# A change to a kernel

A Trainium2 kernel in Tile. Each change is traced through the code before it is run; then its result is given, and at the end why.

## The kernel

This version passes the check below.

~~~python
import math
from functools import partial
from contextlib import ExitStack
import numpy as np
import concourse.bass as bass
import concourse.tile as tile
from concourse import mybir
from concourse.masks import make_identity
from concourse._compat import with_exitstack
F32 = mybir.dt.float32
BF16 = mybir.dt.bfloat16
U8 = mybir.dt.uint8
U32 = mybir.dt.uint32
I32 = mybir.dt.int32
AF = mybir.ActivationFunctionType
ALU = mybir.AluOpType
AX = mybir.AxisListType
PSUM = bass.MemoryType.PSUM
P = 128
EPS = 1e-5
NEG = -1e30
TAKEN = -3e38
MAGIC = 12582912.0
PI_IN = 3.1415925
C1 = 6.28125
C2 = 2.0 * math.pi - C1
NA, NCC = 16, 32
DC = 32
def bc(ap, axis, n):
    ap = ap.unsqueeze(axis)
    shape = list(ap.shape)
    shape[axis] = n
    return ap.broadcast_to(shape)
@with_exitstack
def tile_kernel(ctx: ExitStack, tc: tile.TileContext, a: dict, out: bass.AP):
    nc = tc.nc
    x, cx = a["x"], a["ctx_768"]
    B, T, D = x.shape
    G, DV = cx.shape[1:]
    H, DH = 4, 32
    KTOP = 32
    HID = a["L0_xattn_W1"].shape[1]
    NST = a["L0_xattn_A_re"].shape[1]
    NE, _, NI = a["L0_ffn_rt_gate"].shape
    NT, NG, DK = T // P, G // P, DV // 2
    ND, NH, NIC, NF = D // P, HID // P, NI // P, T // P
    NFFT = 2 * T
    SCALE = 1.0 / float(np.sqrt(np.float32(DH)))
    const = ctx.enter_context(tc.tile_pool(name="const", bufs=1))
    wpool = ctx.enter_context(tc.tile_pool(name="wpool", bufs=5))
    pa = ctx.enter_context(tc.tile_pool(name="pa", bufs=1))
    pk = ctx.enter_context(tc.tile_pool(name="pk", bufs=2))
    pr = ctx.enter_context(tc.tile_pool(name="pr", bufs=1))
    ps_sc = ctx.enter_context(tc.tile_pool(name="ps_sc", bufs=1, space=PSUM))
    ps_ac = ctx.enter_context(tc.tile_pool(name="ps_ac", bufs=1, space=PSUM))
    ps_mm = ctx.enter_context(tc.tile_pool(name="ps_mm", bufs=4, space=PSUM))
    ctx.enter_context(nc.allow_non_contiguous_dma(reason="small vectors"))
    V, S, GP, TE = nc.vector, nc.scalar, nc.gpsimd, nc.tensor
    def bank(name):
        return ps_mm.tile([P, 512], F32, tag="mm", name=name)
    ident = const.tile([P, P], F32, name="ident")
    make_identity(nc, ident)
    ones = const.tile([P, P], F32, name="ones")
    V.memset(ones, 1.0)
    ones16 = const.tile([P, P], BF16, name="ones16")
    V.memset(ones16, 1.0)
    mhalf = const.tile([P, NT], F32, name="mhalf")
    V.memset(mhalf, -0.5)
    alt = const.tile([P, 1], F32, name="alt")
    altrow = const.tile([1, P], F32, name="altrow")
    nc.sync.dma_start(altrow, a["alt"].rearrange("(o p) -> o p", o=1))
    nc.sync.dma_start(alt, a["alt"].rearrange("(p o) -> p o", o=1))
    def load_x(b):
        t = pk.tile([P, NT, D], F32, tag="x", name=f"x{b}")
        nc.sync.dma_start(t, x[b].rearrange("(c p) d -> p c d", p=P))
        return t
    def load_ctx(b):
        t = pa.tile([P, NG, DV], F32, tag="cx", name=f"cx{b}")
        nc.sync.dma_start(t, cx[b].rearrange("(c p) d -> p c d", p=P))
        m = pa.tile([P, G], U8, tag="vm8", name=f"vm8_{b}")
        nc.scalar.dma_start(m, a["mask_BxS2_bf1"][b : b + 1, :].broadcast_to([P, G]))
        return t, m
    x_next, ctx_next = load_x(0), load_ctx(0)
    wq = const.tile([P, ND, P], F32, name="wq")
    nc.sync.dma_start(wq, a["L0_xattn_Wq"].rearrange("(c p) n -> p c n", p=P))
    wk = const.tile([DK, 2, P], F32, name="wk")
    nc.sync.dma_start(wk, a["L0_xattn_Wk"].rearrange("(c p) n -> p c n", p=DK))
    wv = const.tile([DK, 2, D], F32, name="wv")
    nc.sync.dma_start(wv, a["L0_xattn_Wv"].rearrange("(c p) n -> p c n", p=DK))
    tm8 = const.tile([B * NT, P], U8, name="tm8")
    nc.sync.dma_start(tm8, a["mask_BxS_bf1"].rearrange("b (c p) -> (b c) p", p=P))
    tmf = const.tile([B * NT, P], F32, name="tmf")
    V.tensor_copy(tmf, tm8)
    tmask = const.tile([P, B * NT], F32, name="tmask")
    pt = bank("pt_tm")
    TE.transpose(pt[:, : B * NT], tmf, ident[: B * NT, : B * NT])
    V.tensor_copy(tmask, pt[:, : B * NT])
    ftab = const.tile([P, NF, 2, T], F32, name="ftab")
    wfi = const.tile([P, ND, 2 * D], F32, name="wfi")
    wfo = const.tile([P, ND, 2 * D], F32, name="wfo")
    rows = const.tile([P, 2 * D], F32, name="rows")
    gate = const.tile([P, ND, NE], F32, name="gate")
    gin = const.tile([P, D], F32, name="gin")
    bin_ = const.tile([P, D], F32, name="bin_")
    gout = const.tile([P, D], F32, name="gout")
    bout = const.tile([P, D], F32, name="bout")
    gff = const.tile([P, ND], F32, name="gff")
    bff = const.tile([P, ND], F32, name="bff")
    b1 = const.tile([P, NH], F32, name="b1")
    scal = const.tile([P, 3], F32, name="scal")
    iota8 = const.tile([P, NE], F32, name="iota8")
    kr = const.tile([P, NF, D], F32, name="kr")
    ki = const.tile([P, NF, D], F32, name="ki")
    kn = const.tile([1, D], F32, name="kn")
    def row(v, n):
        return v.rearrange("(o d) -> o d", o=1).broadcast_to([n, v.shape[0]])
    def ln_stats(src, name):
        st = pk.tile([P, NT, 6], F32, tag="lnst", name=f"st_{name}")
        mv = pk.tile([P, NT, 2], F32, tag="lnmv", name=f"mv_{name}")
        rs = pk.tile([P, NT], F32, tag="lnrs", name=f"rs_{name}")
        for t in range(NT):
            V.bn_stats(st[:, t, :], src[:, t, :])
            V.bn_aggr(mv[:, t, :], st[:, t, :])
        GP.tensor_scalar(rs, mv[:, :, 1], EPS, None, ALU.add)
        GP.tensor_tensor(rs, rs, mhalf, ALU.pow)
        return mv, rs
    def normalise(dst, src, mv, rs):
        for t in range(NT):
            V.tensor_scalar(dst[:, t, :], src[:, t, :], mv[:, t, 0:1], rs[:, t : t + 1],
                            ALU.subtract, ALU.mult)
    def transposed(src, tag, name, g=None, b=None):
        t_ = pr.tile([P, ND, T], F32, tag=tag, name=name)
        for c in range(ND):
            p_ = bank(f"{name}_p{c}")
            for t in range(NT):
                TE.transpose(p_[:, t * P : (t + 1) * P], src[:, t, c * P : (c + 1) * P], ident)
            if g is None:
                S.copy(t_[:, c, :], p_)
            else:
                S.activation(t_[:, c, :], p_, AF.Identity, bias=b[:, c : c + 1], scale=g[:, c : c + 1])
        return t_
    def setup():
        q = nc.scalar
        us = pr.tile([P, 8, D], F32, tag="yf", name="us")
        raws = pr.tile([P, 4, D], F32, tag="xe", name="raws")
        ats = pr.tile([P, 4, D], F32, tag="hT", name="ats")
        dds = pk.tile([P, 4, D], F32, tag="xr", name="dds")
        ld = us[:, 6, :]
        q.dma_start(ld, row(a["L0_xattn_log_dt"], P))
        for i, n in enumerate(("A_re", "A_im", "C_re", "C_im")):
            r = raws[:, i, :].rearrange("p (c h n) -> p c h n", c=ND, h=2)
            for h in range(2):
                q.dma_start(r[:, :, h, :], a["L0_xattn_" + n].rearrange("(c p) n -> p c n", p=P))
        q.dma_start(scal[:, 0:1], row(a["L0_xattn_mod_gate"], P))
        q.dma_start(scal[:, 1:2], row(a["g_xattn"], P))
        q.dma_start(scal[:, 2:3], row(a["g_ffn"], P))
        q.dma_start(wfi, a["L0_xattn_W_film_in"].rearrange("(c p) n -> p c n", p=P))
        q.dma_start(rows[0:1, :], row(a["L0_xattn_b_film_in"], 1))
        q.dma_start(rows[32:33, :], row(a["L0_xattn_b_film_out"], 1))
        q.dma_start(rows[64:65, :D], row(a["L0_xattn_b2"], 1))
        q.dma_start(gin, row(a["L0_xattn_g_norm_in"], P))
        q.dma_start(bin_, row(a["L0_xattn_b_norm_in"], P))
        nc.sync.dma_start(ftab, a["ftab"].rearrange("(c p) r f -> p c r f", p=P))
        q.dma_start(wfo, a["L0_xattn_W_film_out"].rearrange("(c p) n -> p c n", p=P))
        q.dma_start(gout, row(a["L0_xattn_g_norm_out"], P))
        q.dma_start(bout, row(a["L0_xattn_b_norm_out"], P))
        q.dma_start(gff, a["L0_xattn_g_ffn"].rearrange("(c p) -> p c", p=P))
        q.dma_start(bff, a["L0_xattn_b_ffn"].rearrange("(c p) -> p c", p=P))
        q.dma_start(b1, a["L0_xattn_b1"].rearrange("(c p) -> p c", p=P))
        q.dma_start(gate, a["L0_ffn_gate_w"].rearrange("(c p) e -> p c e", p=P))
        dskip = const.tile([1, D], F32, name="dskip")
        q.dma_start(dskip, row(a["L0_xattn_D_skip"], 1))
        yield
        io = const.tile([P, NCC], I32, name="io")
        GP.iota(io, pattern=[[1, NCC]], base=0, channel_multiplier=0)
        ioc = const.tile([P, NCC], F32, name="ioc")
        GP.tensor_copy(ioc, io)
        ioa = const.tile([P, NA], F32, name="ioa")
        GP.tensor_scalar(ioa, ioc[:, :NA], float(NCC), None, ALU.mult)
        GP.tensor_copy(iota8, ioc[:, :NE])
        S.activation(scal[:, 1:3], scal[:, 1:3], AF.Tanh)
        for w in (wfi, wfo):
            GP.tensor_scalar(w, w, scal[:, 0:1], None, ALU.mult)
        for r0 in (0, 32):
            V.tensor_scalar(rows[r0 : r0 + 1, :D], rows[r0 : r0 + 1, :D],
                            scal[r0 : r0 + 1, 0:1], 1.0, ALU.mult, ALU.add)
            V.tensor_scalar(rows[r0 : r0 + 1, D:], rows[r0 : r0 + 1, D:],
                            scal[r0 : r0 + 1, 0:1], None, ALU.mult)
        for t_ in (gout, bout):
            GP.tensor_scalar(t_, t_, scal[:, 1:2], None, ALU.mult)
        yield
        kx, rx, px, dt = (us[:, i, :] for i in range(4))
        V.tensor_scalar(kx, ld, 1.0 / math.log(2.0), MAGIC, ALU.mult, ALU.add)
        V.tensor_scalar(kx, kx, MAGIC, None, ALU.subtract)
        V.tensor_scalar(kx, kx, -126.0, 127.0, ALU.max, ALU.min)
        V.scalar_tensor_tensor(rx, kx, -0.693359375, ld, ALU.mult, ALU.add)
        V.scalar_tensor_tensor(rx, kx, 2.12194440e-4, rx, ALU.mult, ALU.add)
        V.tensor_scalar(px, rx, 1.0 / 5040, None, ALU.mult)
        for k in (720, 120, 24, 6, 2, 1):
            V.scalar_tensor_tensor(px, px, 1.0 / k, rx, ALU.add, ALU.mult)
        two = us[:, 4, :]
        V.tensor_scalar(two.bitcast(I32), kx, 127.0, 8388608.0, ALU.add, ALU.mult)
        V.scalar_tensor_tensor(dt, px, 1.0, two, ALU.add, ALU.mult)
        yield
        at = {}
        for i, n in enumerate(("A_re", "A_im", "C_re", "C_im")):
            p_ = bank("p_" + n)
            for c in range(ND):
                TE.transpose(p_[:, c * P : (c + 1) * P],
                             raws[:, i, c * P : (c + 1) * P], ident)
            t_ = ats[:, i, :]
            S.copy(t_, p_[:, :D])
            at[n] = t_
        ar, ai, cr, ci = (at[n] for n in ("A_re", "A_im", "C_re", "C_im"))
        dr, di, uu, vv = (dds[:, i, :] for i in range(4))
        V.tensor_mul(dr, ar, dt)
        V.tensor_mul(di, ai, dt)
        def reduced(r, th, k):
            V.tensor_scalar(k, th, 1.0 / (2.0 * math.pi), MAGIC, ALU.mult, ALU.add)
            V.tensor_scalar(k, k, MAGIC, None, ALU.subtract)
            V.scalar_tensor_tensor(r, k, -C1, th, ALU.mult, ALU.add)
            V.scalar_tensor_tensor(r, k, -C2, r, ALU.mult, ALU.add)
            V.tensor_scalar(r, r, PI_IN, -PI_IN, ALU.min, ALU.max)
        def small(tag):
            return us[:, int(tag[1]), :]
        th, e1, w0 = small("u0"), small("u1"), small("u2")
        S.activation(th, dr, AF.Tanh, scale=0.5)
        V.tensor_scalar(w0, th, -1.0, 1.0, ALU.mult, ALU.add)
        V.reciprocal(w0, w0)
        V.scalar_tensor_tensor(e1, th, 2.0, w0, ALU.mult, ALU.mult)
        rd, sb, hs = small("u3"), small("u4"), small("u5")
        reduced(rd, di, w0)
        S.activation(sb, rd, AF.Sin)
        S.activation(hs, rd, AF.Sin, scale=0.5)
        V.scalar_tensor_tensor(hs, hs, -2.0, hs, ALU.mult, ALU.mult)
        er, ei = small("u2"), small("u0")
        V.scalar_tensor_tensor(er, hs, 1.0, e1, ALU.add, ALU.mult)
        V.tensor_add(er, er, hs)
        V.scalar_tensor_tensor(ei, e1, 1.0, sb, ALU.add, ALU.mult)
        xr, xi, w1 = small("u3"), small("u4"), small("u1")
        V.tensor_mul(xr, cr, er)
        V.tensor_mul(w1, ci, ei)
        V.tensor_sub(xr, xr, w1)
        V.tensor_mul(xi, cr, ei)
        V.tensor_mul(w1, ci, er)
        V.tensor_add(xi, xi, w1)
        a2, w2 = small("u5"), small("u2")
        V.tensor_mul(a2, ar, ar)
        V.tensor_mul(w2, ai, ai)
        V.tensor_add(a2, a2, w2)
        V.reciprocal(a2, a2)
        dcr, dci = small("u0"), small("u1")
        V.tensor_mul(dcr, xr, ar)
        V.tensor_mul(w2, xi, ai)
        V.tensor_add(dcr, dcr, w2)
        V.tensor_mul(dcr, dcr, a2)
        V.tensor_mul(dci, xi, ar)
        V.tensor_mul(w2, xr, ai)
        V.tensor_sub(dci, dci, w2)
        V.tensor_mul(dci, dci, a2)
        lo, hi = slice(0, NST), slice(NST, 2 * NST)
        V.tensor_scalar(uu[lo], dcr[lo], 2.0, None, ALU.mult)
        V.tensor_scalar(uu[hi], dci[hi], -2.0, None, ALU.mult)
        V.tensor_scalar(vv[lo], dci[lo], -2.0, None, ALU.mult)
        V.tensor_scalar(vv[hi], dcr[hi], -2.0, None, ALU.mult)
        yield
        ktime = pr.tile([P, NF, D], F32, tag="xm", name="ktime")
        for s in range(D // DC):
            ds = slice(s * DC, (s + 1) * DC)
            def big(pool, tag, n, name):
                return pool.tile([P, DC * n], F32, tag=tag, name=f"{name}{s}").rearrange(
                    "p (d n) -> p d n", n=n)
            ta, tk, tp = big(pk, "ga", NA, "ta"), big(pk, "sg", NA, "tk"), big(pk, "t2", NA, "tp")
            V.tensor_mul(ta, bc(di[:, ds], 2, NA), bc(ioa, 1, DC))
            reduced(ta, ta, tk)
            S.activation(tk, ta, AF.Sin, scale=0.5)
            S.activation(ta, ta, AF.Sin)
            V.scalar_tensor_tensor(tk, tk, -2.0, tk, ALU.mult, ALU.mult)
            V.scalar_tensor_tensor(tk, tk, 1.0, bc(uu[:, ds], 2, NA), ALU.add, ALU.mult)
            GP.tensor_mul(ta, ta, bc(vv[:, ds], 2, NA))
            V.tensor_add(tk, tk, ta)
            GP.tensor_mul(tp, bc(dr[:, ds], 2, NA), bc(ioa, 1, DC))
            S.activation(tp, tp, AF.Exp)
            V.tensor_mul(tp, tp, tk)
            qa, qk, qq = big(pr, "xe", NCC, "qa"), big(pr, "hT", NCC, "qk"), big(pk, "xr", NCC, "qq")
            V.tensor_mul(qa, bc(di[:, ds], 2, NCC), bc(ioc, 1, DC))
            reduced(qa, qa, qk)
            S.activation(qk[lo], qa[lo], AF.Sin, scale=0.5)
            S.activation(qk[hi], qa[hi], AF.Sin)
            V.scalar_tensor_tensor(qk[lo], qk[lo], -2.0, qk[lo], ALU.mult, ALU.mult)
            V.tensor_scalar(qk[lo], qk[lo], 1.0, None, ALU.add)
            GP.tensor_mul(qq, bc(dr[:, ds], 2, NCC), bc(ioc, 1, DC))
            S.activation(qq, qq, AF.Exp)
            V.tensor_mul(qq, qq, qk)
            pz = bank(f"pz{s}")
            for d in range(DC):
                TE.matmul(pz[:NCC, d * NA : (d + 1) * NA], qq[:, d, :], tp[:, d, :],
                          start=True, stop=True)
            z = pz[:NCC].rearrange("p (d t j) -> p j t d", t=NF, j=NA // NF)
            for j in range(NA // NF):
                S.copy(ktime[j * NCC : (j + 1) * NCC, :, ds], z[:, j])
            yield
        V.tensor_add(ktime[0:1, 0, :], ktime[0:1, 0, :], dskip)
        cf = const.tile([P, NF], F32, name="cf")
        V.memset(cf, 2.0 / NFFT)
        V.memset(cf[0:1, 0:1], 1.0 / NFFT)
        for f in range(NF):
            pf = bank(f"pf{f}")
            for r in range(2):
                for t in range(NF):
                    TE.matmul(pf[:, r * D : (r + 1) * D], ftab[:, t, r, f * P : (f + 1) * P],
                              ktime[:, t, :], start=(t == 0), stop=(t == NF - 1))
            V.tensor_scalar(kr[:, f, :], pf[:, :D], cf[:, f : f + 1], None, ALU.mult)
            V.tensor_scalar(ki[:, f, :], pf[:, D:], cf[:, f : f + 1], None, ALU.mult)
        pn = bank("pn_k")
        for t in range(NF):
            TE.matmul(pn[0:1, :D], alt, ktime[:, t, :], start=(t == 0), stop=(t == NF - 1))
        V.tensor_scalar(kn, pn[0:1, :D], 1.0 / NFFT, None, ALU.mult)
        yield
    class St:
        pass
    def attention(b, s):
        nonlocal x_next, ctx_next
        s.x = x_next
        cxt, vm = ctx_next
        cT = pa.tile([DK, 2, G], F32, tag="cT", name=f"cT{b}")
        for k in range(2):
            for q in range(G // 512):
                p_ = bank(f"pc{b}_{k}_{q}")
                for i in range(4):
                    TE.transpose(p_[:DK, i * P : (i + 1) * P],
                                 cxt[:, q * 4 + i, k * DK : (k + 1) * DK], ident)
                S.copy(cT[:, k, q * 512 : (q + 1) * 512], p_[:DK])
        kT = pk.tile([P, G], F32, tag="kT", name=f"kT{b}")
        for q in range(G // 512):
            p_ = bank(f"pk{b}_{q}")
            for k in range(2):
                TE.matmul(p_, wk[:, k, :], cT[:, k, q * 512 : (q + 1) * 512],
                          start=(k == 0), stop=(k == 1))
            S.copy(kT[:, q * 512 : (q + 1) * 512], p_)
        s.xt = pk.tile([P, NT, D], F32, tag="xt", name=f"xt{b}")
        mu = pk.tile([P, NT], F32, tag="mu", name=f"mu{b}")
        va = pk.tile([P, NT], F32, tag="va", name=f"va{b}")
        V.tensor_reduce(mu, s.x, AX.X, ALU.add)
        GP.tensor_scalar(mu, mu, 1.0 / D, None, ALU.mult)
        for t in range(NT):
            V.tensor_scalar(s.xt[:, t, :], s.x[:, t, :], mu[:, t : t + 1], None, ALU.subtract)
            sq = pk.tile([P, D], F32, tag="cn", name=f"sq{b}_{t}")
            S.activation(sq, s.xt[:, t, :], AF.Square, accum_out=va[:, t : t + 1])
        GP.tensor_scalar(va, va, 1.0 / D, EPS, ALU.mult, ALU.add)
        GP.tensor_tensor(va, va, mhalf, ALU.pow)
        for t in range(NT):
            V.tensor_scalar(s.xt[:, t, :], s.xt[:, t, :], va[:, t : t + 1], None, ALU.mult)
        xT = pa.tile([P, ND, T], F32, tag="xT", name=f"xT{b}")
        for c in range(ND):
            p_ = bank(f"px{b}_{c}")
            for t in range(NT):
                TE.transpose(p_[:, t * P : (t + 1) * P], s.xt[:, t, c * P : (c + 1) * P], ident)
            S.copy(xT[:, c, :], p_)
        qT = pk.tile([P, T], F32, tag="qT", name=f"qT{b}")
        p_ = bank(f"pq{b}")
        for c in range(ND):
            TE.matmul(p_, wq[:, c, :], xT[:, c, :], start=(c == 0), stop=(c == ND - 1))
        S.copy(qT, p_)
        mb = pa.tile([P, G], BF16, tag="mb", name=f"mb{b}")
        V.tensor_scalar(mb, vm, -NEG, NEG, ALU.mult, ALU.add)
        nv = pk.tile([P, 2], F32, tag="nv", name=f"nv{b}")
        V.tensor_reduce(nv[:, 0:1], vm, AX.X, ALU.max)
        V.reciprocal(nv[:, 1:2], nv[:, 0:1])
        tw = pk.tile([P, NT], F32, tag="tw", name=f"tw{b}")
        V.tensor_mul(nv[:, 0:1], nv[:, 0:1], nv[:, 1:2])
        V.tensor_scalar(tw, tmask[:, b * NT : (b + 1) * NT], nv[:, 0:1], 1.0 / H,
                        ALU.mult, ALU.mult)
        v = pa.tile([P, NG, D], F32, tag="v", name=f"v{b}")
        for g2 in range(NG // 2):
            p_ = bank(f"pv{b}_{g2}")
            for i in range(2):
                g = 2 * g2 + i
                for k in range(2):
                    TE.matmul(p_[:, i * D : (i + 1) * D], cT[:, k, g * P : (g + 1) * P], wv[:, k, :],
                              start=(k == 0), stop=(k == 1))
            S.copy(v[:, 2 * g2 : 2 * g2 + 2, :].rearrange("p g d -> p (g d)"), p_)
        if b + 1 < B:
            ctx_next = load_ctx(b + 1)
        s.ct = pk.tile([P, ND, T], F32, tag="ct", name=f"ct{b}", bufs=1)
        yield
        for t in range(NT):
            acc = pk.tile([P, G], F32, tag="acc", name=f"acc{b}_{t}")
            for h in range(H):
                hp = slice(h * DH, (h + 1) * DH)
                h1 = slice(h * DH, h * DH + 1)
                n = f"{b}_{t}_{h}"
                pS = ps_sc.tile([P, G], F32, tag="sc", name="pS" + n)
                for q in range(G // 512):
                    qs = slice(q * 512, (q + 1) * 512)
                    TE.matmul(pS[:, qs], qT[hp, t * P : (t + 1) * P], kT[hp, qs],
                              start=True, stop=False)
                    TE.matmul(pS[:, qs], ones16[h1, :], mb[h1, qs], start=False, stop=True)
                sc = pk.tile([P, G], F32, tag="s", name="sc" + n)
                S.copy(sc, pS)
                wk_ = pk.tile([P, G], F32, tag="w", name="wk" + n)
                top = pk.tile([P, KTOP], F32, tag="top", name="top" + n)
                sm = pk.tile([P, 4], F32, tag="sm", name="sm" + n)
                for r in range(KTOP // 8):
                    src = sc if r == 0 else wk_
                    V.max(top[:, r * 8 : r * 8 + 8], src)
                    if r == 0:
                        GP.tensor_scalar(sm[:, 0:1], top[:, 0:1], -SCALE, None, ALU.mult)
                    V.match_replace(wk_, top[:, r * 8 : r * 8 + 8], src, TAKEN)
                S.activation(top, top, AF.Exp, bias=sm[:, 0:1], scale=SCALE, accum_out=sm[:, 1:2])
                S.activation(sc, sc, AF.Exp, bias=sm[:, 0:1], scale=SCALE)
                S.activation(wk_, wk_, AF.Exp, bias=sm[:, 0:1], scale=SCALE)
                GP.tensor_sub(sc, sc, wk_)
                V.reciprocal(sm[:, 2:3], sm[:, 1:2])
                GP.tensor_mul(sm[:, 3:4], sm[:, 2:3], tw[:, t : t + 1])
                if h == 0:
                    V.tensor_scalar(acc, sc, sm[:, 3:4], None, ALU.mult)
                else:
                    V.scalar_tensor_tensor(acc, sc, sm[:, 3:4], acc, ALU.mult, ALU.add)
                yield
            aT = pa.tile([P, NG, P], F32, tag="aT", name=f"aT{b}_{t}")
            for q in range(NG // 4):
                p_ = bank(f"pa{b}_{t}_{q}")
                for i in range(4):
                    g = 4 * q + i
                    TE.transpose(p_[:, i * P : (i + 1) * P], acc[:, g * P : (g + 1) * P], ident)
                S.copy(aT[:, 4 * q : 4 * q + 4, :].rearrange("p g t -> p (g t)"), p_)
            p_ = bank(f"pct{b}_{t}")
            for g in range(NG):
                TE.matmul(p_[:, :D], aT[:, g, :], v[:, g, :], start=(g == 0), stop=(g == NG - 1))
            cn = pk.tile([P, D], F32, tag="cn", name=f"cn{b}_{t}")
            S.copy(cn, p_[:, :D])
            p2 = bank(f"pcT{b}_{t}")
            for c in range(ND):
                TE.transpose(p2[:, c * P : (c + 1) * P], cn[:, c * P : (c + 1) * P], ident)
            S.copy(s.ct[:, :, t * P : (t + 1) * P],
                   p2[:, : ND * P].rearrange("p (c t) -> p c t", c=ND))
    def film(w, r0, s, t, name):
        p_ = bank(name)
        for c in range(ND):
            TE.matmul(p_, s.ct[:, c, t * P : (t + 1) * P], w[:, c, :], start=(c == 0), stop=False)
        TE.matmul(p_, ones[r0 : r0 + 1, :], rows[r0 : r0 + 1, :], start=False, stop=True)
        return p_
    def wtile(name, ap):
        t_ = wpool.tile([P, 1024], F32, tag="w", name=name)
        k = ap.shape[0] // P
        t3 = t_.rearrange("p (c n) -> p c n", c=k)
        nc.sync.dma_start(t3, ap.rearrange("(c p) n -> p c n", p=P))
        return t3
    def expert(e, b):
        names = ("gate", "up", "down")
        if e < 0:
            return [wtile(f"sh_{n}{b}", a["L0_ffn_sh_" + n]) for n in names]
        return [wtile(f"rt_{n}{b}_{e}", a["L0_ffn_rt_" + n][e]) for n in names]
    def add_to(acc, i, n, lhs, rhs):
        for t in range(NT):
            TE.matmul(acc[:, t, :], lhs(t), rhs, start=(i == 0 and t % 2 == 0),
                      stop=(i == n - 1), skip_group_check=True)
    def cols(ga, t):
        return ga[:, t * P : (t + 1) * P]
    def rest(b, s):
        w1 = [wtile(f"w1_{b}_{c}", a["L0_xattn_W1"][c * P : (c + 1) * P, :]) for c in range(ND)]
        w2 = [wtile(f"w2_{b}_{c}", a["L0_xattn_W2"][c * 512 : (c + 1) * 512, :]) for c in range(NH // 4)]
        mv, rs = ln_stats(s.xt, f"b{b}")
        xm = pr.tile([P, NT, D], F32, tag="xm", name=f"xm{b}")
        normalise(xm, s.xt, mv, rs)
        for t in range(NT):
            p_ = film(wfi, 0, s, t, f"pfi{b}_{t}")
            GP.tensor_mul(xm[:, t, :], xm[:, t, :], gin)
            GP.tensor_add(xm[:, t, :], xm[:, t, :], bin_)
            V.tensor_mul(xm[:, t, :], xm[:, t, :], p_[:, :D])
            V.tensor_add(xm[:, t, :], xm[:, t, :], p_[:, D:])
            yield
        yf = pr.tile([P, NF, 2, D], F32, tag="yf", name=f"yf{b}")
        for f in range(NF):
            p_ = bank(f"pxf{b}_{f}")
            for r in range(2):
                for t in range(NF):
                    TE.matmul(p_[:, r * D : (r + 1) * D], ftab[:, t, r, f * P : (f + 1) * P],
                              xm[:, t, :], start=(t == 0), stop=(t == NF - 1))
            p3 = p_.rearrange("p (r d) -> p r d", r=2)
            t2 = pk.tile([P, 2, D], F32, tag="t2", name=f"t2_{b}_{f}")
            V.tensor_mul(yf[:, f], p3, bc(kr[:, f, :], 1, 2))
            V.tensor_mul(t2, p3, bc(ki[:, f, :], 1, 2))
            GP.tensor_sub(yf[:, f, 0, :], yf[:, f, 0, :], t2[:, 1, :])
            GP.tensor_add(yf[:, f, 1, :], yf[:, f, 1, :], t2[:, 0, :])
            yield
        p_ = bank(f"pxn{b}")
        for t in range(NF):
            TE.matmul(p_[0:1, :D], alt, xm[:, t, :], start=(t == 0), stop=(t == NF - 1))
        yn = pk.tile([1, D], F32, tag="yn", name=f"yn{b}")
        V.tensor_mul(yn, p_[0:1, :D], kn)
        xr = pk.tile([P, NT, D], F32, tag="xr", name=f"xr{b}")
        for t in range(NT):
            p_ = bank(f"py{b}_{t}")
            for f in range(NF):
                for r in range(2):
                    TE.matmul(p_[:, :D], ftab[:, f, r, t * P : (t + 1) * P], yf[:, f, r, :],
                              start=(f == 0 and r == 0), stop=False)
            TE.matmul(p_[:, :D], altrow, yn, start=False, stop=True)
            S.copy(xr[:, t, :], p_[:, :D])
            p_ = film(wfo, 32, s, t, f"pfo{b}_{t}")
            V.tensor_mul(xr[:, t, :], xr[:, t, :], p_[:, :D])
            V.tensor_add(xr[:, t, :], xr[:, t, :], p_[:, D:])
            GP.tensor_add(xr[:, t, :], xr[:, t, :], s.xt[:, t, :])
            yield
        mv, rs = ln_stats(xr, f"c{b}")
        hh = pr.tile([P, NT, D], F32, tag="xm", name=f"hh{b}")
        normalise(hh, xr, mv, rs)
        hT = transposed(hh, "hT", f"hT{b}", gff, bff)
        acc = ps_ac.tile([P, NT, D], F32, tag="ac", name=f"am{b}")
        for k in range(NH):
            p_ = bank(f"pm{b}_{k}")
            for c in range(ND):
                TE.matmul(p_, w1[c][:, 0, k * P : (k + 1) * P], hT[:, c, :],
                          start=(c == 0), stop=(c == ND - 1))
            ga = pk.tile([P, T], F32, tag="ga", name=f"ga{b}_{k}")
            S.activation(ga, p_, AF.Gelu, bias=b1[:, k : k + 1])
            add_to(acc, k, NH + 1, lambda t: ga[:, t * P : (t + 1) * P], w2[k // 4][:, k % 4, :])
            if k % 2:
                yield
        add_to(acc, NH, NH + 1, lambda t: ones[64:65, :], rows[64:65, :D])
        ew = expert(-1, b)
        V.tensor_add(xr, xr, acc)
        mv, rs = ln_stats(xr, f"d{b}")
        normalise(xr, xr, mv, rs)
        for t in range(NT):
            GP.tensor_mul(xr[:, t, :], xr[:, t, :], gout)
            GP.tensor_add(s.x[:, t, :], s.x[:, t, :], bout)
            GP.tensor_add(xr[:, t, :], xr[:, t, :], s.x[:, t, :])
        yield
        mv, rs = ln_stats(xr, f"e{b}")
        hd = pr.tile([P, NT, D], F32, tag="xm", name=f"hd{b}")
        normalise(hd, xr, mv, rs)
        hdT = transposed(hd, "hT", f"hdT{b}")
        pg = bank(f"pg{b}")
        for t in range(NT):
            for c in range(ND):
                TE.matmul(pg[:, t * NE : (t + 1) * NE], hdT[:, c, t * P : (t + 1) * P], gate[:, c, :],
                          start=(c == 0), stop=(c == ND - 1))
        lg = pk.tile([P, NT, NE], F32, tag="lg", name=f"lg{b}", bufs=1)
        V.tensor_copy(lg, pg[:, : NT * NE].rearrange("p (t e) -> p t e", e=NE))
        mx = pk.tile([P, NT, 8], F32, tag="mx", name=f"mx{b}", bufs=1)
        ix = pk.tile([P, NT, 8], U32, tag="ix", name=f"ix{b}", bufs=1)
        for t in range(NT):
            V.max(mx[:, t, :], lg[:, t, :])
            V.max_index(ix[:, t, :], mx[:, t, :], lg[:, t, :])
        fx = pk.tile([P, NT], F32, tag="fx", name=f"fx{b}", bufs=1)
        V.tensor_copy(fx, ix[:, :, 0])
        sg_ = pk.tile([P, NT], F32, tag="sg_", name=f"sgm{b}", bufs=1)
        S.activation(sg_, mx[:, :, 0], AF.Exp, scale=-1.0)
        V.tensor_scalar(sg_, sg_, 1.0, None, ALU.add)
        V.reciprocal(sg_, sg_)
        we = pk.tile([P, NT, NE], F32, tag="we", name=f"we{b}", bufs=1)
        pw = bank(f"pw{b}")
        for t in range(NT):
            V.tensor_scalar(we[:, t, :], iota8, fx[:, t : t + 1], sg_[:, t : t + 1],
                            ALU.is_equal, ALU.mult)
            TE.transpose(pw[:NE, t * P : (t + 1) * P], we[:, t, :], ident)
        wT = pk.tile([NE, T], F32, tag="wT", name=f"wT{b}", bufs=1)
        V.tensor_copy(wT, pw[:NE])
        yield
        acc = ps_ac.tile([P, NT, D], F32, tag="ac", name=f"ae{b}")
        n = (NE + 1) * NIC
        late = None
        for e in range(-1, NE):
            wg, wu, wd = ew
            if e + 1 < NE:
                ew = expert(e + 1, b)
            if e < 0:
                xe = hdT
            else:
                pb = bank(f"pb{b}_{e}")
                TE.matmul(pb, ident[:NE, e : e + 1].broadcast_to([NE, P]), wT, start=True, stop=True)
                xe = pr.tile([P, ND, T], F32, tag="xe", name=f"xe{b}_{e}")
                V.tensor_mul(xe, hdT, bc(pb, 1, ND))
            for i in range(NIC):
                isl = slice(i * P, (i + 1) * P)
                p1, p2 = bank(f"p1_{b}_{e}_{i}"), bank(f"p2_{b}_{e}_{i}")
                for p_, w in ((p1, wg), (p2, wu)):
                    for c in range(ND):
                        TE.matmul(p_, w[:, c, isl], xe[:, c, :], start=(c == 0), stop=(c == ND - 1))
                sg = pk.tile([P, T], F32, tag="sg", name=f"sg{b}_{e}_{i}")
                S.activation(sg, p1, AF.Silu)
                ga = pk.tile([P, T], F32, tag="ga", name=f"ge{b}_{e}_{i}")
                V.tensor_mul(ga, sg, p2)
                if late is not None:
                    late()
                late = partial(add_to, acc, (e + 1) * NIC + i, n, partial(cols, ga), wd[:, i, :])
                if i % 2:
                    yield
        late()
        V.scalar_tensor_tensor(xr, acc, scal[:, 2:3], xr, ALU.mult, ALU.add)
        nc.sync.dma_start(out[b].rearrange("(c p) d -> p c d", p=P), xr)
        yield
    def together(first, second):
        (g1, n1), (g2, n2) = first, second
        i1 = i2 = 0
        live1, live2 = g1 is not None, g2 is not None
        while live1 or live2:
            if live1 and (not live2 or i1 * n2 <= i2 * n1):
                live1 = next(g1, StopIteration) is not StopIteration
                i1 += 1
            elif live2:
                live2 = next(g2, StopIteration) is not StopIteration
                i2 += 1
    n_att, n_rest, n_set = NT * H + 2, 38, 6 + D // DC
    before = None
    for b in range(B):
        s = St()
        other = (setup(), n_set) if before is None else (rest(b - 1, before), n_rest)
        together((attention(b, s), n_att), other)
        if b + 1 < B:
            x_next = load_x(b + 1)
        before = s
    together((None, 1), (rest(B - 1, before), n_rest))
_INS = [
    "x", "ctx_768", "mask_BxS_bf1", "mask_BxS2_bf1", "g_xattn", "g_ffn",
    *("L0_xattn_" + n for n in (
        "Wq Wk Wv W_film_in b_film_in W_film_out b_film_out g_norm_in b_norm_in g_norm_out b_norm_out "
        "g_ffn b_ffn W1 b1 W2 b2 log_dt A_re A_im C_re C_im D_skip mod_gate").split()),
    *("L0_ffn_" + n for n in "gate_w sh_gate sh_up sh_down rt_gate rt_up rt_down".split()),
]
def _tables(t):
    k = np.outer(np.arange(t), np.arange(t)) % (2 * t)
    w = k * (np.pi / t)
    alt = np.where(np.arange(P) % 2, -1.0, 1.0)
    return {"ftab": np.stack([np.cos(w), -np.sin(w)], 1).astype(np.float32), "alt": alt.astype(np.float32)}
def kernel(**inputs):
    import concourse.bacc as _bacc
    from concourse.bass_utils import run_bass_kernel_spmd as _run
    nc = _bacc.Bacc("TRN2", target_bir_lowering=False, num_devices=1)
    given = {n: np.ascontiguousarray(inputs[n]) for n in _INS}
    for n, v in given.items():
        if v.dtype == np.bool_:
            given[n] = v.view(np.uint8)
    given["L0_xattn_mod_gate"] = given["L0_xattn_mod_gate"].reshape(1)
    shape = given["x"].shape
    given.update(_tables(shape[1]))
    arrays, args = {}, {}
    for n, v in given.items():
        arrays[f"in_{n}_dram"] = v
        args[n] = nc.dram_tensor(f"in_{n}_dram", v.shape, mybir.dt.from_np(v.dtype), kind="ExternalInput").ap()
    o = nc.dram_tensor("out_0_dram", shape, F32, kind="ExternalOutput").ap()
    with tile.TileContext(nc) as tc:
        tile_kernel(tc, args, o)
    r = _run(nc, [arrays], core_ids=[0])
    return r.results[0]["out_0_dram"]
~~~

## The check

Each version is built for the chip and then run in the instruction-level simulator with its race detector on. The run must end, and the outputs must be finite and agree with the reference within bounds. A version can fail by a data race, a semaphore race, a deadlock, NaN or inf, wrong values, a read of memory that it has not written, or a refusal by the build. The simulator fills memory that was never written with NaN and refuses most reads of bytes that still belong to an earlier tile. Tile gives a tile its slot at its first write; tiles of one tag take their slots in the order in which the code first writes them, while other ready work may be reordered; a deadlock over slots is found when the kernel is built.

## Change 1, to the kernel above

~~~diff
--- before.py
+++ after.py
@@ -46,11 +46,16 @@
     ND, NH, NIC, NF = D // P, HID // P, NI // P, T // P
     NFFT = 2 * T
     SCALE = 1.0 / float(np.sqrt(np.float32(DH)))
+    GROUPS = [range(0, 4), range(4, 7), range(7, 8)]
+    CAPS = [len(g) * T for g in GROUPS]
+    NBLK = [c // P + NE - 1 for c in CAPS]
+    ROWS = [NE * c + (NE - 1) * P for c in CAPS]
     const = ctx.enter_context(tc.tile_pool(name="const", bufs=1))
     wpool = ctx.enter_context(tc.tile_pool(name="wpool", bufs=5))
     pa = ctx.enter_context(tc.tile_pool(name="pa", bufs=1))
     pk = ctx.enter_context(tc.tile_pool(name="pk", bufs=2))
     pr = ctx.enter_context(tc.tile_pool(name="pr", bufs=1))
+    dr = ctx.enter_context(tc.tile_pool(name="dr", bufs=1, space=bass.MemoryType.DRAM))
     ps_sc = ctx.enter_context(tc.tile_pool(name="ps_sc", bufs=1, space=PSUM))
     ps_ac = ctx.enter_context(tc.tile_pool(name="ps_ac", bufs=1, space=PSUM))
     ps_mm = ctx.enter_context(tc.tile_pool(name="ps_mm", bufs=4, space=PSUM))
@@ -64,6 +69,10 @@
     V.memset(ones, 1.0)
     ones16 = const.tile([P, P], BF16, name="ones16")
     V.memset(ones16, 1.0)
+    before16 = const.tile([P, P], BF16, name="before16")
+    V.memset(before16, 1.0)
+    GP.affine_select(before16, before16, pattern=[[1, P]], compare_op=ALU.is_gt, fill=0.0,
+                     base=0, channel_multiplier=-1)
     mhalf = const.tile([P, NT], F32, name="mhalf")
     V.memset(mhalf, -0.5)
     alt = const.tile([P, 1], F32, name="alt")
@@ -109,6 +118,16 @@
     b1 = const.tile([P, NH], F32, name="b1")
     scal = const.tile([P, 3], F32, name="scal")
     iota8 = const.tile([P, NE], F32, name="iota8")
+    iotab = const.tile([P, NCC], F32, name="iotab")
+    xtab = [dr.tile([r, D], F32, name=f"xtab{i}") for i, r in enumerate(ROWS)]
+    ytab = [dr.tile([n * P, D], F32, name=f"ytab{i}") for i, n in enumerate(NBLK)]
+    cum = [const.tile([P, NT + 1, NE], BF16, name=f"cum{i}") for i in range(len(GROUPS))]
+    eid = [const.tile([P, c // P], F32, name=f"eid{i}") for i, c in enumerate(CAPS)]
+    rank = [const.tile([P, c // P], F32, name=f"rank{i}") for i, c in enumerate(CAPS)]
+    idx = [const.tile([P, c // P], I32, name=f"idx{i}") for i, c in enumerate(CAPS)]
+    blk = [const.tile([P, 2, n], I32, name=f"blk{i}") for i, n in enumerate(NBLK)]
+    for t_ in cum:
+        GP.memset(t_, 0.0)
     kr = const.tile([P, NF, D], F32, name="kr")
     ki = const.tile([P, NF, D], F32, name="ki")
     kn = const.tile([1, D], F32, name="kn")
@@ -170,6 +189,13 @@
         q.dma_start(gate, a["L0_ffn_gate_w"].rearrange("(c p) e -> p c e", p=P))
         dskip = const.tile([1, D], F32, name="dskip")
         q.dma_start(dskip, row(a["L0_xattn_D_skip"], 1))
+        zero = wpool.tile([P, 1024], F32, tag="w", name="zero")
+        GP.memset(zero, 0.0)
+        for t_, r in zip(xtab, ROWS):
+            for r0 in range(0, r, 512):
+                n = min(512, r - r0) // P
+                nc.sync.dma_start(t_[r0 : r0 + n * P, :].rearrange("(p n) d -> p (n d)", n=n),
+                                  zero[:, : n * D])
         yield
         io = const.tile([P, NCC], I32, name="io")
         GP.iota(io, pattern=[[1, NCC]], base=0, channel_multiplier=0)
@@ -178,6 +204,7 @@
         ioa = const.tile([P, NA], F32, name="ioa")
         GP.tensor_scalar(ioa, ioc[:, :NA], float(NCC), None, ALU.mult)
         GP.tensor_copy(iota8, ioc[:, :NE])
+        GP.tensor_copy(iotab, ioc)
         S.activation(scal[:, 1:3], scal[:, 1:3], AF.Tanh)
         for w in (wfi, wfo):
             GP.tensor_scalar(w, w, scal[:, 0:1], None, ALU.mult)
@@ -357,7 +384,7 @@
             for t in range(NT):
                 TE.transpose(p_[:, t * P : (t + 1) * P], s.xt[:, t, c * P : (c + 1) * P], ident)
             S.copy(xT[:, c, :], p_)
-        qT = pk.tile([P, T], F32, tag="qT", name=f"qT{b}")
+        qT = pk.tile([P, T], F32, tag="qT", name=f"qT{b}", bufs=1)
         p_ = bank(f"pq{b}")
         for c in range(ND):
             TE.matmul(p_, wq[:, c, :], xT[:, c, :], start=(c == 0), stop=(c == ND - 1))
@@ -441,17 +468,14 @@
             TE.matmul(p_, s.ct[:, c, t * P : (t + 1) * P], w[:, c, :], start=(c == 0), stop=False)
         TE.matmul(p_, ones[r0 : r0 + 1, :], rows[r0 : r0 + 1, :], start=False, stop=True)
         return p_
-    def wtile(name, ap):
-        t_ = wpool.tile([P, 1024], F32, tag="w", name=name)
+    def wtile(name, ap, pool=wpool, tag="w"):
+        t_ = pool.tile([P, 1024], F32, tag=tag, name=name)
         k = ap.shape[0] // P
         t3 = t_.rearrange("p (c n) -> p c n", c=k)
         nc.sync.dma_start(t3, ap.rearrange("(c p) n -> p c n", p=P))
         return t3
-    def expert(e, b):
-        names = ("gate", "up", "down")
-        if e < 0:
-            return [wtile(f"sh_{n}{b}", a["L0_ffn_sh_" + n]) for n in names]
-        return [wtile(f"rt_{n}{b}_{e}", a["L0_ffn_rt_" + n][e]) for n in names]
+    def shared(b):
+        return [wtile(f"sh_{n}{b}", a["L0_ffn_sh_" + n]) for n in ("gate", "up", "down")]
     def add_to(acc, i, n, lhs, rhs):
         for t in range(NT):
             TE.matmul(acc[:, t, :], lhs(t), rhs, start=(i == 0 and t % 2 == 0),
@@ -488,7 +512,7 @@
         p_ = bank(f"pxn{b}")
         for t in range(NF):
             TE.matmul(p_[0:1, :D], alt, xm[:, t, :], start=(t == 0), stop=(t == NF - 1))
-        yn = pk.tile([1, D], F32, tag="yn", name=f"yn{b}")
+        yn = pk.tile([1, D], F32, tag="yn", name=f"yn{b}", bufs=1)
         V.tensor_mul(yn, p_[0:1, :D], kn)
         xr = pk.tile([P, NT, D], F32, tag="xr", name=f"xr{b}")
         for t in range(NT):
@@ -520,7 +544,7 @@
             if k % 2:
                 yield
         add_to(acc, NH, NH + 1, lambda t: ones[64:65, :], rows[64:65, :D])
-        ew = expert(-1, b)
+        ew = shared(b)
         V.tensor_add(xr, xr, acc)
         mv, rs = ln_stats(xr, f"d{b}")
         normalise(xr, xr, mv, rs)
@@ -545,53 +569,143 @@
         for t in range(NT):
             V.max(mx[:, t, :], lg[:, t, :])
             V.max_index(ix[:, t, :], mx[:, t, :], lg[:, t, :])
-        fx = pk.tile([P, NT], F32, tag="fx", name=f"fx{b}", bufs=1)
+        gi, b0 = group_of(b)
+        js = slice((b - b0) * NT, (b - b0 + 1) * NT)
+        fx = eid[gi][:, js]
         V.tensor_copy(fx, ix[:, :, 0])
         sg_ = pk.tile([P, NT], F32, tag="sg_", name=f"sgm{b}", bufs=1)
         S.activation(sg_, mx[:, :, 0], AF.Exp, scale=-1.0)
         V.tensor_scalar(sg_, sg_, 1.0, None, ALU.add)
         V.reciprocal(sg_, sg_)
-        we = pk.tile([P, NT, NE], F32, tag="we", name=f"we{b}", bufs=1)
+        oh = pk.tile([P, NT, NE], BF16, tag="oh", name=f"oh{b}", bufs=1)
+        cu = cum[gi]
+        for t in range(NT):
+            V.tensor_scalar(oh[:, t, :], iota8, fx[:, t : t + 1], None, ALU.is_equal)
+            V.tensor_add(cu[:, t + 1, :], cu[:, t, :], oh[:, t, :])
         pw = bank(f"pw{b}")
-        for t in range(NT):
-            V.tensor_scalar(we[:, t, :], iota8, fx[:, t : t + 1], sg_[:, t : t + 1],
-                            ALU.is_equal, ALU.mult)
-            TE.transpose(pw[:NE, t * P : (t + 1) * P], we[:, t, :], ident)
-        wT = pk.tile([NE, T], F32, tag="wT", name=f"wT{b}", bufs=1)
-        V.tensor_copy(wT, pw[:NE])
+        oh2 = oh.rearrange("p t e -> p (t e)")
+        TE.matmul(pw[:, : NT * NE], before16, oh2, start=True, stop=False)
+        TE.matmul(pw[:, : NT * NE], ones16, cu[:, :NT, :].rearrange("p t e -> p (t e)"),
+                  start=False, stop=True)
+        rk = pk.tile([P, NT, NE], F32, tag="rk", name=f"rk{b}", bufs=1)
+        V.tensor_mul(rk, pw[:, : NT * NE].rearrange("p (t e) -> p t e", e=NE), oh)
+        rn = pk.tile([P, NT], F32, tag="rn", name=f"rn{b}", bufs=1)
+        V.tensor_reduce(rank[gi][:, js], rk, AX.X, ALU.add)
+        V.scalar_tensor_tensor(rn, fx, float(CAPS[gi]), rank[gi][:, js], ALU.mult, ALU.add)
+        ix_ = idx[gi][:, js]
+        V.tensor_copy(ix_, rn)
+        V.tensor_copy(cu[:, 0, :], cu[:, NT, :])
+        for t in range(NT):
+            GP.tensor_scalar(hd[:, t, :], hd[:, t, :], sg_[:, t : t + 1], None, ALU.mult)
+        for t in range(NT):
+            GP.indirect_dma_start(out=xtab[gi], out_offset=bass.IndirectOffsetOnAxis(ap=ix_[:, t : t + 1], axis=0),
+                                  in_=hd[:, t, :], in_offset=None)
+        if b + 1 == b0 + len(GROUPS[gi]):
+            blocks_of(gi)
         yield
         acc = ps_ac.tile([P, NT, D], F32, tag="ac", name=f"ae{b}")
-        n = (NE + 1) * NIC
+        wg, wu, wd = ew
         late = None
-        for e in range(-1, NE):
-            wg, wu, wd = ew
-            if e + 1 < NE:
-                ew = expert(e + 1, b)
-            if e < 0:
-                xe = hdT
-            else:
-                pb = bank(f"pb{b}_{e}")
-                TE.matmul(pb, ident[:NE, e : e + 1].broadcast_to([NE, P]), wT, start=True, stop=True)
-                xe = pr.tile([P, ND, T], F32, tag="xe", name=f"xe{b}_{e}")
-                V.tensor_mul(xe, hdT, bc(pb, 1, ND))
-            for i in range(NIC):
-                isl = slice(i * P, (i + 1) * P)
-                p1, p2 = bank(f"p1_{b}_{e}_{i}"), bank(f"p2_{b}_{e}_{i}")
-                for p_, w in ((p1, wg), (p2, wu)):
-                    for c in range(ND):
-                        TE.matmul(p_, w[:, c, isl], xe[:, c, :], start=(c == 0), stop=(c == ND - 1))
-                sg = pk.tile([P, T], F32, tag="sg", name=f"sg{b}_{e}_{i}")
-                S.activation(sg, p1, AF.Silu)
-                ga = pk.tile([P, T], F32, tag="ga", name=f"ge{b}_{e}_{i}")
-                V.tensor_mul(ga, sg, p2)
-                if late is not None:
-                    late()
-                late = partial(add_to, acc, (e + 1) * NIC + i, n, partial(cols, ga), wd[:, i, :])
-                if i % 2:
-                    yield
+        for i in range(NIC):
+            isl = slice(i * P, (i + 1) * P)
+            p1, p2 = bank(f"p1_{b}_{i}"), bank(f"p2_{b}_{i}")
+            for p_, w in ((p1, wg), (p2, wu)):
+                for c in range(ND):
+                    TE.matmul(p_, w[:, c, isl], hdT[:, c, :], start=(c == 0), stop=(c == ND - 1))
+            sg = pk.tile([P, T], F32, tag="sg", name=f"sg{b}_{i}")
+            S.activation(sg, p1, AF.Silu)
+            ga = pk.tile([P, T], F32, tag="ga", name=f"ge{b}_{i}")
+            V.tensor_mul(ga, sg, p2)
+            if late is not None:
+                late()
+            late = partial(add_to, acc, i, NIC, partial(cols, ga), wd[:, i, :])
+            if i % 2:
+                yield
         late()
         V.scalar_tensor_tensor(xr, acc, scal[:, 2:3], xr, ALU.mult, ALU.add)
         nc.sync.dma_start(out[b].rearrange("(c p) d -> p c d", p=P), xr)
+        yield
+    def group_of(b):
+        gi = next(i for i, g in enumerate(GROUPS) if b in g)
+        return gi, GROUPS[gi][0]
+    def blocks_of(gi):
+        n, nt = NBLK[gi], CAPS[gi] // P
+        pc = bank(f"pcnt{gi}")
+        TE.matmul(pc[:, :NE], ones16, cum[gi][:, 0, :], start=True, stop=True)
+        w_ = pk.tile([P, 4, NE], F32, tag="bw", name=f"bw{gi}", bufs=1)
+        nb, en = w_[:, 0, :], w_[:, 1, :]
+        V.tensor_scalar(nb, pc[:, :NE], 63.5, 1.0 / P, ALU.add, ALU.mult)
+        V.tensor_scalar(nb, nb, MAGIC, MAGIC, ALU.add, ALU.subtract)
+        V.tensor_copy(en[:, 0:1], nb[:, 0:1])
+        for e in range(1, NE):
+            V.tensor_add(en[:, e : e + 1], en[:, e - 1 : e], nb[:, e : e + 1])
+        cm = pk.tile([P, 2, n, NE - 1], F32, tag="t2", name=f"cm{gi}")
+        V.tensor_tensor(cm[:, 0], bc(iotab[:, :n], 2, NE - 1), bc(en[:, : NE - 1], 1, n), ALU.is_ge)
+        V.tensor_mul(cm[:, 1], cm[:, 0], bc(nb[:, : NE - 1], 1, n))
+        rd = pk.tile([P, 2, n], F32, tag="rd", name=f"rd{gi}", bufs=1)
+        V.tensor_reduce(rd, cm, AX.X, ALU.add)
+        V.tensor_sub(rd[:, 1], iotab[:, :n], rd[:, 1])
+        V.tensor_scalar(rd[:, 1], rd[:, 1], float(P), None, ALU.mult)
+        V.scalar_tensor_tensor(rd[:, 1], rd[:, 0], float(CAPS[gi]), rd[:, 1], ALU.mult, ALU.add)
+        V.tensor_copy(blk[gi], rd)
+        st = w_[:, 2, :]
+        V.tensor_sub(st, en, nb)
+        sl = pk.tile([P, nt, NE], F32, tag="t2", name=f"sl{gi}")
+        V.tensor_tensor(sl, bc(iota8, 1, nt), bc(eid[gi], 2, NE), ALU.is_equal)
+        V.tensor_mul(sl, sl, bc(st, 1, nt))
+        sr = pk.tile([P, nt], F32, tag="sr", name=f"sr{gi}", bufs=1)
+        V.tensor_reduce(sr, sl, AX.X, ALU.add)
+        V.scalar_tensor_tensor(sr, sr, float(P), rank[gi], ALU.mult, ALU.add)
+        V.tensor_copy(idx[gi], sr)
+    def block(gi, i):
+        n = f"{gi}_{i}"
+        e = nc.sync.value_load(blk[gi][0:1, 0, i : i + 1], min_val=0, max_val=NE - 1)
+        r = nc.sync.value_load(blk[gi][0:1, 1, i : i + 1], min_val=0, max_val=ROWS[gi] - P)
+        xb = pk.tile([P, D], F32, tag="xb", name=f"xb{n}")
+        nc.sync.dma_start(xb, xtab[gi][bass.ds(r, P), :])
+        room = ((pk, "s"), (pk, "w"), (pk, "acc")) if attended else ((wpool, "w"),) * 3
+        wg, wu, wd = (wtile(f"rt_{m}{n}", a["L0_ffn_rt_" + m][bass.ds(e, 1)].rearrange("o k n -> (o k) n"), *r_)
+                      for m, r_ in zip(("gate", "up", "down"), room))
+        p_ = bank(f"pxb{n}")
+        for c in range(ND):
+            TE.transpose(p_[:, c * P : (c + 1) * P], xb[:, c * P : (c + 1) * P], ident)
+        xT = pk.tile([P, ND, P], F32, tag="xbT", name=f"xbT{n}")
+        S.copy(xT.rearrange("p c t -> p (c t)"), p_[:, : ND * P])
+        p1, p2 = bank(f"pg{n}"), bank(f"pu{n}")
+        for p_, w in ((p1, wg), (p2, wu)):
+            for k in range(NIC):
+                for c in range(ND):
+                    TE.matmul(p_[:, k * P : (k + 1) * P], w[:, c, k * P : (k + 1) * P], xT[:, c, :],
+                              start=(c == 0), stop=(c == ND - 1))
+        sg = pk.tile([P, T], F32, tag="sg", name=f"sgr{n}")
+        S.activation(sg, p1, AF.Silu)
+        ga = pk.tile([P, T], F32, tag="ga", name=f"ger{n}")
+        V.tensor_mul(ga, sg, p2)
+        def down():
+            py = bank(f"pyr{n}")
+            for k in range(NIC):
+                TE.matmul(py[:, :D], ga[:, k * P : (k + 1) * P], wd[:, k, :],
+                          start=(k == 0), stop=(k == NIC - 1))
+            yb = pk.tile([P, D], F32, tag="yb", name=f"yb{n}")
+            S.activation(yb, py[:, :D], AF.Copy, scale=scal[:, 2:3])
+            nc.sync.dma_start(ytab[gi][i * P : (i + 1) * P, :], yb)
+        return down
+    def routed(gi):
+        late = None
+        for i in range(NBLK[gi]):
+            now = block(gi, i)
+            if late is not None:
+                late()
+            late = now
+            yield
+        late()
+        for b in GROUPS[gi]:
+            yg = pr.tile([P, NT, D], F32, tag="xe", name=f"yg{b}")
+            for t in range(NT):
+                j = (b - GROUPS[gi][0]) * NT + t
+                GP.indirect_dma_start(out=yg[:, t, :], out_offset=None, in_=ytab[gi],
+                                      in_offset=bass.IndirectOffsetOnAxis(ap=idx[gi][:, j : j + 1], axis=0))
+            GP.dma_start(out[b].rearrange("(c p) d -> p c d", p=P), yg, accum_op=ALU.add)
         yield
     def together(first, second):
         (g1, n1), (g2, n2) = first, second
@@ -604,16 +718,37 @@
             elif live2:
                 live2 = next(g2, StopIteration) is not StopIteration
                 i2 += 1
-    n_att, n_rest, n_set = NT * H + 2, 38, 6 + D // DC
+    def parts(gens):
+        for g in gens:
+            yield from g
+    def some(g, n):
+        for _ in range(n):
+            if next(g, StopIteration) is StopIteration:
+                return
+            yield
+    n_att, n_rest, n_set = NT * H + 2, 22, 6 + D // DC
+    n_r = [n + 1 for n in NBLK]
+    r0, r1, r2 = (routed(i) for i in range(3))
+    attended = False
+    extra = {5: (r0, 8), 6: (r0, 8), 7: (r0, n_r[0] - 16)}
     before = None
     for b in range(B):
         s = St()
-        other = (setup(), n_set) if before is None else (rest(b - 1, before), n_rest)
+        if before is None:
+            other = (setup(), n_set)
+        else:
+            gens, n = [rest(b - 1, before)], n_rest
+            if b in extra:
+                gens.insert(0, some(*extra[b]))
+                n += extra[b][1]
+            other = (parts(gens), n)
         together((attention(b, s), n_att), other)
         if b + 1 < B:
             x_next = load_x(b + 1)
         before = s
-    together((None, 1), (rest(B - 1, before), n_rest))
+    attended = True
+    together((rest(B - 1, before), n_rest), (r1, n_r[1]))
+    together((None, 1), (r2, n_r[2]))
 _INS = [
     "x", "ctx_768", "mask_BxS_bf1", "mask_BxS2_bf1", "g_xattn", "g_ffn",
     *("L0_xattn_" + n for n in (
~~~

### Trace

1. The hunks in order.
- Constants: GROUPS, CAPS, NBLK, ROWS, and a DRAM pool `dr`.
- `before16`: a strict triangular BF16 mask.
- State tiles: `iotab`, `xtab`, `ytab`, `cum`, `eid`, `rank`, `idx`, `blk`.
- Setup: a `zero` tile (wpool tag "w") is written to all of `xtab`, and `iotab` is filled.
- `qT` and `yn` drop to bufs=1. `wtile` takes a pool and tag. `expert` becomes `shared`.
- `rest`: `wT` and `we` go. One-hot, ranks, scatter DMAs and `blocks_of` come in. The expert loop keeps only the shared expert.
- New `block` and `routed`: value loads, dynamic DMAs, tags xb, xbT, yb, sg, ga, mm, then gather and accumulating DMA into `out`.
- Driver: r0 is spread over b=5..7, r1 goes beside rest(7), r2 last.

2. Sizes. The PSUM tiles and weight shapes imply T=512, D=256, NT=4, ND=2, NE=8, NIC=4, G=1024; the groups imply B=8. CAPS are 2048, 1536, 512. NBLK is 16+7=23, 12+7=19, 4+7=11. ROWS are 17280, 13184, 4992.

3. Are all rows of `xtab` written before a block reads them? 17280 = 33·512+384, so the last trip has n=3 and writes 384 rows. 13184 = 25·512+384 and 4992 = 9·512+384 behave alike. `zero[:, : n * D]` is at most 1024 wide. The padding rows therefore hold 0, and silu(0)·0 = 0 stays finite.

4. Ranks. `affine_select` keeps i−p > 0, so `before16[p,i]` is 1 for p<i. The first matmul counts equal experts at earlier partitions of the same tile. The second sums `cu[:, :NT]`, the per-partition counts before each tile. `cu` at index 0 is zero from `GP.memset`; later `cu[:, 0, :]` takes `cu[:, NT, :]`. Per-partition counts reach at most 16, exact in BF16, and sums are fp32 in PSUM. Ranks are unique, so the scatter indices e·CAP+rank do not repeat, which the Trainium skill's DMA page demands of one scatter. After the last batch `cum[gi][:, 0, :]` holds the totals that `blocks_of` needs.

5. Block counts. (c+63.5)/128 rounded: c=0 gives 0.496→0, c=1 gives 0.504→1, c=128 gives 1.496→1, c=129 gives 1.504→2. That is the ceiling. The total is at most floor((2048+8·127)/128)=23, matching NBLK. Block i takes e as the number of ends ≤ i over seven experts, and the row (i−start)·128+e·CAP. The largest case is all tokens in expert 7, i=22: 2816+14336=17152, exactly ROWS−P. For group 2: 10·128+3584=4864=4992−128. The value bounds hold.

6. Return path. `idx` is rewritten to st·128+rank, the row of `ytab` where that token's block was stored. Every `ytab` slice is written, since `routed` covers all i. The rewrite comes after the scatters that read `idx`; it is a tile, so the read-before-write order is tracked. The scatter, the zero writes and the dynamic reads of `xtab` all go through DRAM tiles.

7. Weighting. Earlier code used `hdT * pb` with pb the sigmoid for the chosen expert. Now `hd` is scaled by `sg_` after `transposed` has read it, so the shared expert still sees unscaled values. `AF.Copy` with `scal[:, 2:3]` applies the ffn gate to `yb`, as `scalar_tensor_tensor` does for the shared part. A [P,1] scale pointer is a form ScalarE takes.

8. wpool slots while r0 is suspended. A block uses three tiles, with the preceding `wd` still held: four of five. After eight blocks one `wd` stays held and rest takes w1 (2) and w2 (2): five of five. `shared` follows after w1 and w2 have their readers. Then block 8 wants three more once the shared tiles are released. No shortage arises.

9. Tag "ga" has two slots. Block 7's `ga` is held by `down`, and the shared loop writes ga(i+1) before tracing `late()` for ga(i). Does that need three? The adds for ga(i) depend only on ga(i), wd and `acc`, not on ga(i+1), and claim no new slot once `acc` is open. They are ready work and can run first, releasing ga(i). In r1 beside rest(7) the same holds: rest's pending add frees its slot, the new block's `ga` then frees pu, and py follows. It is slower, with no cycle.

10. Tags "s", "w", "acc" used for weights: each is 1024 F32 wide, bufs=2, and attention is finished when `attended` is True. `wd` in "acc" needs old plus new, two. Slots suffice.

11. Generators. routed(0) yields 23+1=24 times, and 8+8+8 consumes them, so the gathers of group 0 are issued at b=7. rest(3) runs at b=4 and r0 starts at b=5. rest(6) runs at b=7, ahead of r1. rest(7) finishes before r2. Each `blocks_of` precedes its blocks.

12. Space. New: xb, xbT, yb at 2 KiB each, plus about 1 KiB of small tiles. Removed: `wT` 2 KiB, one `qT` 2 KiB, one `yn` 1 KiB. Net growth is around 2 KiB. DV is not printed, so the total cannot be formed. cm needs 2·23·7=322 of the 512 words in "t2", and sl needs 128. PSUM keeps 4+2+2 banks.

13. `out[b]` is first written by `nc.sync.dma_start` and later read and rewritten by `GP.dma_start(..., accum_op=ALU.add)`. The skill's DMA page warns that an accumulate must wait for an earlier write's semaphore, and states accumulate is for GpSimd, which holds here. For b=7 no later `xr` tile forces a wait on the plain write. The order rests on the framework tracking accesses to `out`, a DRAM tensor outside the pools. The printed lines do not show that it fails to. All accesses go through the same `out` tensor in program order.

14. Weighing. Index arithmetic, bounds, zero fill and slots all close. The riskiest new access is the accumulate into `out[b]`, ordered by dependency tracking after the plain write traced in `rest`; next come the SBUF total and slot pressure on "ga". No certain fault emerged, so a pass is forecast, with a race on `out` as the main alternative.

Verdict before the run: it passes the check (chance of passing: 70 in 100).

### Result

The version passed the check. It also gave the right result on a Trainium2 chip.

## Why change 1 passed

A near version deadlocked:

~~~text
DeadlockException: Deadlock detected!
Tile rt_gate1_1_11193 (needed by I-11194, InstDMACopy from kernel.py::473) is waiting for a slot of tag 'w' of pool 'wpool' (bufs=5); all of that tag's slots are held by rt_down1_0_11136, w1_7_0_11078, w1_7_1_11080, w2_7_0_11082, w2_7_1_11084.
If the tiles on a line above must be live at the same time, raise bufs= for their tag or give some of them another tag.
  line 765, in kernel: with tile.TileContext(nc) as tc:
~~~

From that version to this one (the hunks that bear on the fault; 8 others are left out):

~~~diff
--- before.py
+++ after.py
@@ -467,6 +469,6 @@
         TE.matmul(p_, ones[r0 : r0 + 1, :], rows[r0 : r0 + 1, :], start=False, stop=True)
         return p_
-    def wtile(name, ap):
-        t_ = wpool.tile([P, 1024], F32, tag="w", name=name)
+    def wtile(name, ap, pool=wpool, tag="w"):
+        t_ = pool.tile([P, 1024], F32, tag=tag, name=name)
         k = ap.shape[0] // P
         t3 = t_.rearrange("p (c n) -> p c n", c=k)
@@ -652,6 +664,7 @@
         xb = pk.tile([P, D], F32, tag="xb", name=f"xb{n}")
         nc.sync.dma_start(xb, xtab[gi][bass.ds(r, P), :])
-        wg, wu, wd = (wtile(f"rt_{m}{n}", a["L0_ffn_rt_" + m][bass.ds(e, 1)].rearrange("o k n -> (o k) n"))
-                      for m in ("gate", "up", "down"))
+        room = ((pk, "s"), (pk, "w"), (pk, "acc")) if attended else ((wpool, "w"),) * 3
+        wg, wu, wd = (wtile(f"rt_{m}{n}", a["L0_ffn_rt_" + m][bass.ds(e, 1)].rearrange("o k n -> (o k) n"), *r_)
+                      for m, r_ in zip(("gate", "up", "down"), room))
         p_ = bank(f"pxb{n}")
         for c in range(ND):
@@ -717,4 +730,5 @@
     n_r = [n + 1 for n in NBLK]
     r0, r1, r2 = (routed(i) for i in range(3))
+    attended = False
     extra = {5: (r0, 8), 6: (r0, 8), 7: (r0, n_r[0] - 16)}
     before = None
@@ -733,4 +747,5 @@
             x_next = load_x(b + 1)
         before = s
+    attended = True
     together((rest(B - 1, before), n_rest), (r1, n_r[1]))
     together((None, 1), (r2, n_r[2]))
~~~

The place most likely to break is the weight slots while `r1` runs beside `rest(7)`. `rest` first writes four "w" tiles (`w1`, `w2`), and their first readers, the `pm` matmuls for `w1` and the `add_to` matmuls behind them for `w2`, are traced many yields later. In the near version the routed blocks used `wpool` too, so one slot was left.

By the message, `rt_down1_0` held it and `rt_gate1_1` waited. The message does not name the rest of the cycle, but the code makes it likely. `late()` for block 0 is traced after `block(1)`, so its bank `pyr` stands behind that block's `pg`/`pu` banks in tag "mm". The `pm` banks stand behind them as well. Those `pg` matmuls need `rt_gate1_1`, so neither `rt_down1_0` nor `w1`/`w2` could be released.

Here `attended = True` and `room` send the three weights to `pk` tags "s", "w" and "acc". Each has two slots of 1024 F32 and is free of attention. The old and new `wd` fit the two "acc" slots, and `wpool` serves only `rest(7)`.

`r0` keeps `wpool` safely. `insert(0, ...)` puts its blocks before `rest`, so at most four slots are used among blocks, then one held `wd` plus four. The rule comes from the stated first-write order of a tag and the code. The simulator and chip passes are both shown.

The trace in hindsight. Step 10 decided it: "wd in "acc" needs old plus new, two", with step 8 closing `r0`. Neither counted what `wpool` would have met in `r1`: four `rest(7)` tiles plus a held `wd`, five of five.

Step 12 is false in "about 1 KiB of small tiles". The new constants take 1600 bytes and the small work tiles 608, each tile rounded up to 32 bytes, together 2208, about 2.2 KiB. "Net growth is around 2 KiB" is also false: 6144 + 2208 − 5120 − 160 (`we`, `fx`) = 3072 bytes, 3 KiB.

The pass settles the space doubt of step 12, the "ga" doubt of step 9 as to building, and finds no race at the accumulate into `out` of step 13.

To carry over. When a delayed generator's tiles are interleaved with another's prefetched ones, count the slots held at the worst yield, and check whether each holder's last reader needs a PSUM bank queued behind the waiting tile's reader.
